# A change to a kernel

A Trainium2 kernel in raw Bass. Each change is traced through the code before it is run; then its result is given, and at the end why.

## The inputs

From the reference program:

~~~python
kernel_name = 'mk_conv_preact_d2_conv_nchw512_9f81dd'
~~~

The reference program's inputs, by name, type and shape:

~~~text
x: float32 [8, 512, 64, 64]
L0_conv_Wq: float32 [512, 512]
L0_conv_bq: float32 [512]
L0_conv_Wk: float32 [512, 512]
L0_conv_bk: float32 [512]
L0_conv_Wv: float32 [512, 512]
L0_conv_bv: float32 [512]
L1_conv_norm_g: float32 [512]
L1_conv_norm_b: float32 [512]
L1_conv_in_proj_w: float32 [512, 128]
L1_conv_conv_w: float32 [256, 4]
L1_conv_conv_b: float32 [256]
L1_conv_x_proj_w: float32 [40, 256]
L1_conv_dt_proj_w: float32 [256, 8]
L1_conv_dt_proj_b: float32 [256]
L1_conv_A_log: float32 [256, 16]
L1_conv_D_param: float32 [256]
L1_conv_out_proj_w: float32 [128, 256]
L1_conv_proj_w: float32 [512, 512]
L1_conv_proj_b: float32 [512]
L1_conv_skip_scale: float32 [1]
~~~

## The kernel

This version passes the check below. Parts that the changes do not touch are left out, as marked.

~~~python
import math
from contextlib import ExitStack
import concourse.bass as bass
from concourse import mybir
F32 = mybir.dt.float32
BF16 = mybir.dt.bfloat16
ALU = mybir.AluOpType
ACT = mybir.ActivationFunctionType
AX_X = mybir.AxisListType.X
LN_EXP_SET = "natural_log_exp_and_others"
BATCH = 8
CH = 512
HW = 64
L = HW * HW
P = 128
NCH = CH // P
D_INNER = 256
NH = D_INNER // P
NS = 16
TAPS = 4
DT_RANK = 8
T = 512
NT = L // T
HALO = TAPS - 1
POOL = 4
SS = POOL * POOL
NB = L // SS
GROUP = 16
EPS = 1e-5
SMALL = 1.0 / 64
CUBE = 3.0 ** -0.5
ATT_SCALE = float(CH) ** -0.5
STEPS = NCH * NS
ITEMS = NCH
RING_N = 4
B_ROWS = 8
C_ROWS = 4
SLICE_COLS = T // SS
POOL_U = (0, 1, 2, 7, 8)
NP_U = len(POOL_U)
ND_U = NS - NP_U
U_LEAD = 3
AHEAD = ((), (), (3,), (4, 5), (6,), (), (), (9,), (10,), (11,), (12,), (13,), (14,), (15,), (), ())
AHEAD_LATE = ((), (), (3,), (4,), (5, 6), (), (), (9,), (10,), (11,), (12,), (13,), (14,), (15,), (), ())
def block_ssm_kernel(nc, x, wqkv, bq, bk, bv, norm_g, norm_b, w_in, conv_w, conv_b, w_x, w_dt, dt_b,
                     a_log, d_param, w_out, w_proj, proj_b, skip, eye, group_mean, out):
    with ExitStack() as ctx:
        def sb(name, shape, dt=F32):
            return ctx.enter_context(nc.sbuf_tensor(name, shape, dt))
        def pb(name, shape):
            return ctx.enter_context(nc.psum_tensor(name, shape, F32))
        def sem(name):
            return ctx.enter_context(nc.semaphore(name))
        XR = sb("XR", [P, 3, NCH, T])
        XF, XE, XT = XR[:, 0], XR[:, 1], XR[:, 2]
        XN = sb("XN", [P, NCH, 516])
        YB = sb("YB", [P, NCH, T])
        LV = sb("LV", [P, NCH, T])
        LS = sb("LS", [P, NCH, T])
        RS = sb("RS", [P, T])
        RING = sb("RING", [P, 3 * RING_N, NH, T])
        U, H, G = (RING[:, RING_N * n:RING_N * (n + 1)] for n in range(3))
        BS = sb("BS", [P, B_ROWS, T])
        CS = sb("CS", [P, C_ROWS, T])
        ROWS = sb("ROWS", [2 * NS + DT_RANK, T])
        CROWS = nc.dram_tensor("bc_rows", [2, 2 * NS, T], F32).ap()
        XD = nc.dram_tensor("x1_slices", [NT, P, NCH, T], F32).ap()
        ITEM = sb("ITEM", [P, 7, NH, T])
        DT, XC, ZS, DTX = ITEM[:, 0:2], ITEM[:, 2:4], ITEM[:, 4:6], ITEM[:, 6]
        SK = sb("SK", [P, T])
        YZ = sb("YZ", [P, NH, T])
        EX = sb("EX", [P, NH, T])
        EM = sb("EM", [P, NH, T])
        HS = sb("HS", [P, NCH, NH, NS])
        O = sb("O", [P, NCH, NB])
        S4 = sb("S4", [P, NCH, T // POOL])
        XA = sb("XA", [P, NT, NCH, SLICE_COLS])
        XS = sb("XS", [P, NT, NCH, SLICE_COLS])
        WC = sb("WC", [P, TAPS, D_INNER])
        WZ = sb("WZ", [P, D_INNER])
        WX = sb("WX", [P, NH, 2 * NS + DT_RANK])
        WDT = sb("WDT", [2 * NS + DT_RANK, D_INNER])
        WO = sb("WO", [P, NH, P])
        WP = sb("WP", [P, NCH, CH])
        EYE = sb("EYE", [P, P])
        DD = sb("DD", [P, NH, P])
        MEAN = sb("MEAN", [P, P])
        GM = sb("GM", [P, P])
        AN = sb("AN", [P, NH, NS])
        COL = sb("COL", [P, 46])
        SM = sb("SM", [P, 80])
        ST = sb("ST", [P, NCH, NT, 6])
        SO = sb("SO", [P, NCH, 6])
        BQ, BK, BV = COL[:, 0:4], COL[:, 4:8], COL[:, 8:12]
        NG, NBI, PB = COL[:, 12:16], COL[:, 16:20], COL[:, 20:24]
        CB, DB, DP = COL[:, 24:26], COL[:, 26:28], COL[:, 28:30]
        SKIP, EPSC, BV16, PBF = COL[:, 30:31], COL[:, 31:32], COL[:, 32:36], COL[:, 36:40]
        NSMALL, ONESMALL, CUBE_SHIFT, ZERO, NLOGSMALL, LOGSMALL = (COL[:, n:n + 1] for n in range(40, 46))
        ring_flat = RING.rearrange("p a h t -> p (a h t)")
        XSN = ring_flat[:, 0:1024].rearrange("p (k n) -> p k n", k=NCH)
        OC = ring_flat[:, 1024:2048].rearrange("p (k n) -> p k n", k=NCH)
        XSC = ring_flat[:, 2048:3072].rearrange("p (k n) -> p k n", k=NCH)
        OXP = ring_flat[:, 3072:4096].rearrange("p (k n) -> p k n", k=NCH)
        XAN = ring_flat[:, 4096:5120].rearrange("p (k n) -> p k n", k=NCH)
        item_flat = ITEM.rearrange("p a h t -> p (a h t)")
        WQKV = item_flat[:, 0:3 * NCH * CH].rearrange("p (w k n) -> p w k n", w=3, k=NCH)
        lv_flat = LV.rearrange("p k t -> p (k t)")
        ls_flat = LS.rearrange("p k t -> p (k t)")
        Q = lv_flat[:, 0:1024].rearrange("p (k n) -> p k n", k=NCH)
        K = lv_flat[:, 1024:2048].rearrange("p (k n) -> p k n", k=NCH)
        VS = ls_flat[:, 0:1024].rearrange("p (m n) -> p m n", m=2)
        AT = ls_flat[:, 1024:1536].rearrange("p (m n) -> p m n", m=2)
        ATT = ls_flat[:, 1536:2048].rearrange("p (m n) -> p m n", m=2)
        MV = SM[:, 0:8].rearrange("p (k n) -> p k n", k=NCH)
        OV = SM[:, 8:16].rearrange("p (k n) -> p k n", k=NCH)
        DEV, GVAR, GLN, GRS, GSH, GRS16, GSH16 = (SM[:, 16 + 4 * n:20 + 4 * n] for n in range(7))
        MX, NMX, RSUM, RINV = (SM[:, 48 + 2 * n:50 + 2 * n] for n in range(4))
        COV, M1, V1 = (SM[:, 56 + 4 * n:60 + 4 * n] for n in range(3))
        A2, C2 = SM[:, 68:72], SM[:, 72:76]
        GSQ, GMS = SM[:, 76:80], SM[:, 48:52]
        DA = pb("DA", [P, NH, T])
        DTP = pb("DTP", [P, NH, T])
        YP = pb("YP", [P, NH, T])
        FL = pb("FL", [P, 2, T])
        FP, LP = FL[:, 0, :], FL[:, 1, :]
        SCORE = DTP[:, 0, :]
        da_att = DA.rearrange("p h (a n) -> p (h a) n", n=NB)
        yp_att = YP.rearrange("p h (a n) -> p (h a) n", n=NB)
        w_loaded, wqk_loaded, wv_loaded, x_pro_f, x_pro_e, x_pro_t, x_front, x_end, x_stat, x1_stored, stored = (
            sem(n) for n in ("w_loaded", "wqk_loaded", "wv_loaded", "x_pro_f", "x_pro_e", "x_pro_t", "x_front", "x_end", "x_stat",
                             "x1_stored", "stored"))
        wc_ready, wp_folded, dd_ready, logsmall_ready, an_exp, an_ready, pbf_ps, pbf_ready, mean_ready = (
            sem(n) for n in ("wc_ready", "wp_folded", "dd_ready", "logsmall_ready", "an_exp", "an_ready", "pbf_ps", "pbf_ready", "mean_ready"))
        u_dve, u_pool, dA_ready, scanned, g_ready, state_kept, g_summed = (
            sem(n) for n in ("u_dve", "u_pool", "dA_ready", "scanned", "g_ready", "state_kept", "g_summed"))
        rows_ready, rows_stored, capped = (sem(n) for n in ("rows_ready", "rows_stored", "capped"))
        b_landed = tuple(sem(f"b_landed_{n}") for n in range(B_ROWS // 2))
        c_landed = tuple(sem(f"c_landed_{n}") for n in range(C_ROWS // 2))
        (xi_ready, xi_copied, z_ready, xc_ready, zs_ready, skip_ready, dbc_ready, dtp_ready, relu_ready, e_ready,
         excess_ready, l_ready, small_ready, square_ready, poly_ready, large_ready, dt_begun, dt_ready, dtx_ready, dtx_copied,
         yz_ready, out_ready, yb_ready) = (
            sem(n) for n in ("xi_ready", "xi_copied", "z_ready", "xc_ready", "zs_ready", "skip_ready", "dbc_ready",
                             "dtp_ready", "relu_ready", "e_ready", "excess_ready", "l_ready", "small_ready",
                             "square_ready", "poly_ready", "large_ready", "dt_begun", "dt_ready", "dtx_ready", "dtx_copied", "yz_ready",
                             "out_ready", "yb_ready"))
        (x1_ready, v_ready, mu1_ready, cen1_ready, sq1_ready, var1_ready, log1_ready, rstd1_ready, scaled1, halo_kept,
         xn_ready) = (
            sem(n) for n in ("x1_ready", "v_ready", "mu1_ready", "cen1_ready", "sq1_ready", "var1_ready",
                             "log1_ready", "rstd1_ready", "scaled1", "halo_kept", "xn_ready"))
        (mu2_ready, cen2_ready, sq2_ready, var2_ready, log2_ready, rstd2_ready, yn_ready, proj_ready, final_ready) = (
            sem(n) for n in ("mu2_ready", "cen2_ready", "sq2_ready", "var2_ready", "log2_ready", "rstd2_ready",
                             "yn_ready", "proj_ready", "final_ready"))
        (s4_ready, stats_done, x_aggr, gmean_ready, dev_ready, gvar_ready, glog_ready, grstd_ready, gshift_ready,
         pooled_norm, q_ps, k_ps, v_ps, q_ready, k_ready, v_ready_att, score_ps, max_ready, negmax_ready, prob_exp,
         rsum_inv, prob_ready, probT_ps, probT_ready, o_ps, o_ready, o_stats, o_aggr, o_centred, xs_centred, cov_ready,
         moments_ready, state_zeroed, chain) = (
            sem(n) for n in ("s4_ready", "stats_done", "x_aggr", "gmean_ready", "dev_ready", "gvar_ready",
                             "glog_ready", "grstd_ready", "gshift_ready", "pooled_norm", "q_ps", "k_ps", "v_ps",
                             "q_ready", "k_ready", "v_ready_att", "score_ps", "max_ready", "negmax_ready", "prob_exp",
                             "rsum_inv", "prob_ready", "probT_ps", "probT_ready", "o_ps", "o_ready", "o_stats",
                             "o_aggr", "o_centred", "xs_centred", "cov_ready", "moments_ready", "state_zeroed", "chain"))
        block = ctx.enter_context(nc.Block())
        W_LOADS = 20
        CHAIN = 12
        def pool_u(n):
            return n // NS * NP_U + sum(1 for s in POOL_U if s <= n % NS)
        def dve_u(n):
            return n + 1 - pool_u(n)
        def slot(n):
            return n % RING_N
        def used(n):
            return RING_N
        def rows_count(i, q, groups):
            return 16 * (i * (NS // 2 // groups) + q // groups + 1)
        def late(j):
            return 1 if j == 3 else 0
        def proj_bank(o, tail=False):
            return FP if (o % 2 if tail else o == 2) else LP
        def tile_blocks(t):
            blocks = T // SS
            return O[:, :, bass.ds(t * blocks, blocks)].unsqueeze(3).broadcast_to([P, NCH, blocks, SS])
        @block.sync
        def _(sp):
            def x_slice(b, t):
                return x[b].rearrange("(k p) l -> p k l", p=P)[:, :, bass.ds(t * T, T)]
            def load_front(b, t):
                sp.dma_start(XF, x_slice(b, t)).then_inc(x_front, 16)
            def load_qkv(w, loaded):
                sp.dma_start(WQKV[:, w], wqkv[w].rearrange("(k p) n -> p k n", p=P)).then_inc(loaded, 16)
            def keep_x1(t, tile):
                sp.wait_ge(v_ready, tile + 1)
                sp.dma_start(XD[t], XF).then_inc(x1_stored, 16)
            def next_front(b, t, tile):
                sp.wait_ge(x1_stored, tile * 16 + 16)
                load_front(b, t)
            def load_end(t, tile, first=False):
                if not first:
                    sp.wait_ge(stored, tile * 16)
                sp.dma_start(XE, XD[t]).then_inc(x_end, 16)
            def store_end(b, t, tile):
                sp.wait_ge(final_ready, tile * NCH + NCH)
                sp.dma_start(out[b].rearrange("(k p) l -> p k l", p=P)[:, :, bass.ds(t * T, T)], XE).then_inc(stored, 16)
            def load_stat(b, t):
                sp.wait_ge(stats_done, b * NT + t)
                sp.dma_start(XT, x_slice(b, t)).then_inc(x_stat, 16)
            def store_rows(tile, i):
                sp.wait_ge(rows_ready, tile * ITEMS + i + 1)
                sp.dma_start(CROWS[i % 2], ROWS[0:2 * NS, :]).then_inc(rows_stored, 16)
            def load_c(tile, i, q, first=False):
                n = i * NS + 2 * q
                if not (first and q < 2):
                    sp.wait_ge(g_ready, tile * STEPS + (n - 2))
                at = 2 * q % C_ROWS
                sp.dma_start(CS[:, at:at + 2, :],
                             CROWS[i % 2, NS + 2 * q:NS + 2 * q + 2, :].rearrange("(o s) t -> o s t", o=1)
                             .broadcast_to([P, 2, T])).then_inc(c_landed[q % (C_ROWS // 2)], 16)
            def load_b(i, q):
                at = 2 * q % B_ROWS
                sp.dma_start(BS[:, at:at + 2, :],
                             CROWS[i % 2, 2 * q:2 * q + 2, :].rearrange("(o s) t -> o s t", o=1)
                             .broadcast_to([P, 2, T])).then_inc(b_landed[q % (B_ROWS // 2)], 16)
            def window(tile, w, after, first=False, front=True):
                for q in range(NS // 2):
                    load_c(tile, w, q, first=first)
                    if q < 6:
                        load_b(w, q + 2)
                    if front and q == 4:
                        store_rows(tile, w + 1)
                    if front and q == 6:
                        sp.wait_ge(rows_stored, tile * (16 * ITEMS) + 16 * (w + 2))
                    if front and q > 5:
                        load_b(w + 1, q - 6)
                    if q in after:
                        after[q]()
            def image(b, more=True):
                tile = b * NT
                def step(t, first=False, last=False):
                    at = tile + t
                    window(at, 2, {
                        **({0: lambda: load_stat(b + 1, t)} if more else {}),
                        **({} if first else {2: lambda: store_end(b, t - 1, at - 1)})})
                    window(at, 3, {
                        1: lambda: keep_x1(t + 1, at + 1),
                        **({4: lambda: next_front(b, t + 2, at + 1)} if not last else {}),
                        **({4: lambda: next_front(b + 1, 0, at + 1)} if last and more else {}),
                        **({4: lambda: sp.wait_ge(x1_stored, at * 16 + 32)} if last and not more else {})})
                    window(at, 4, {1: lambda: load_end(t, at, first=first)})
                    window(at, 5, {})
                store_rows(tile, 0)
                sp.wait_ge(rows_stored, b * (16 * ITEMS * NT) + 16)
                load_b(0, 0)
                load_b(0, 1)
# ... lines 253 to 299 left out
        def _(pe):
            def mm(*a, **k):
                return pe.matmul(*a, **k)
            def state_sum(tile, n, first=False):
                i, s = n // NS, n % NS
                if s == 0 and not first:
                    pe.wait_ge(yz_ready, tile * ITEMS + i)
                pe.wait_ge(g_ready, tile * STEPS + n + 1)
                for h in range(NH):
                    last = mm(YP[:, h, :], EYE[:, :], G[:, slot(n), h, :], start=(s == 0), stop=(s == NS - 1))
                last.then_inc(g_summed, 1)
            def d_term(i):
                for h in range(NH):
                    mm(YP[:, h, :], DD[:, h, :], XC[:, i % 2, h, :], start=False, stop=False)
            def xi_half(tile, i, h):
                for k in range(TAPS):
                    last = mm(FL[:, h, :], WC[:, k, h * P:(h + 1) * P], XN[:, i % ITEMS, k:k + T],
                              start=(k == 0), stop=(k == TAPS - 1))
                last.then_inc(xi_ready, 1)
            def z_both(tile, i):
                pe.wait_ge(xi_copied, tile * (2 * ITEMS) + 2 * i + 2)
                for h in range(NH):
                    last = mm(FL[:, h, :], WZ[:, h * P:(h + 1) * P], XN[:, i % ITEMS, HALO:HALO + T],
                              start=True, stop=True)
                last.then_inc(z_ready, 1)
            def dbc(tile, i):
                pe.wait_ge(xc_ready, tile * ITEMS + i + 1)
                pe.wait_ge(zs_ready, tile * ITEMS + i + 1)
                for h in range(NH):
                    last = mm(FP[0:2 * NS + DT_RANK, :], WX[:, h, :], XC[:, i % 2, h, :],
                              start=(h == 0), stop=(h == NH - 1))
                last.then_inc(dbc_ready, 1)
            def dt_proj(tile, i, h):
                if h == 0:
                    pe.wait_ge(rows_ready, tile * ITEMS + i + 1)
                else:
                    pe.wait_ge(relu_ready, tile * (2 * ITEMS) + 2 * i + 1)
                mm(FP[:, :], WDT[2 * NS:, h * P:(h + 1) * P], ROWS[2 * NS:, :],
                   start=True, stop=True).then_inc(dtp_ready, 1)
            def out_proj(tile, i):
                pe.wait_ge(yz_ready, tile * ITEMS + i + 1)
                for h in range(NH):
                    last = mm(LP[:, :], WO[:, h, :], YZ[:, h, :], start=(h == 0), stop=(h == NH - 1))
                last.then_inc(out_ready, 1)
            def channel_mean(src, ready, ks):
                for k in ks:
                    last = mm(LP[:, :], MEAN[:, :], src[:, k, :], start=(k == 0), stop=(k == NCH - 1))
                if k == NCH - 1:
                    last.then_inc(ready, 1)
            def proj(o, ks, tail=False):
                for k in ks:
                    last = mm(proj_bank(o, tail)[:, :], WP[:, k, o * P:(o + 1) * P], LS[:, k, :],
                              start=(k == 0), stop=(k == NCH - 1))
                if k == NCH - 1:
                    last.then_inc(proj_ready, 1)
            def front_left(tile, i):
                pe.wait_ge(relu_ready, tile * (2 * ITEMS) + 2 * i + 2)
            def xi_first(tile, i):
                pe.wait_ge(xn_ready, tile * ITEMS + i + 1)
                xi_half(tile, i, 0)
            def xi_second(tile, w, first, ln2):
                j = w % ITEMS
                ahead = tile + w // ITEMS
                if j in (0, 2) and not first:
                    pe.wait_ge(yb_ready, tile * ITEMS + w - 1)
                if j == 1 and ln2:
                    pe.wait_ge(log2_ready, ahead)
                if j == 2 and ln2:
                    pe.wait_ge(final_ready, (ahead - 1) * NCH + NCH)
                if j == 3:
                    pe.wait_ge(scaled1, ahead + 2)
                xi_half(tile, w + 1, 1)
            def window(tile, w, first=False, front=True, ln1=True, ln2=True):
                j = w % ITEMS
                d = late(j)
                ahead = tile + w // ITEMS
                for s in range(NS):
# ... lines 377 to 432 left out
                    if j == 2 and ln1:
# ... lines 434 to 442 left out
                        if s == 12:
                            channel_mean(LS, var1_ready, (2, 3))
                    if front and s == NS - 1 and j != 2:
                        front_left(tile, w + 1)
                        xi_first(tile, w + 2)
# ... lines 448 to 462 left out
                def values(m):
                    for k in range(NCH):
                        last = mm(FL[:, m, :], XSN[:, k, m * P:(m + 1) * P], WQKV[:, 2, k, :],
                                  start=(k == 0), stop=(k == NCH - 1))
                    return last
# ... lines 468 to 526 left out
                    last = mm(FL[:, 0, o:o + 1], WP[:, k, o * P:(o + 1) * P], NBI[:, k:k + 1],
                              start=(k == 0), stop=(k == NCH - 1), skip_group_check=True)
            last.then_inc(pbf_ps, 1)
            pe.wait_ge(pbf_ready, 1)
            pe.wait_ge(wp_folded, NCH)
            pe.wait_ge(wc_ready, TAPS)
            pe.wait_ge(dd_ready, NH)
            pe.wait_ge(mean_ready, 1)
            with pe.Fori(0, BATCH) as b:
                attention(b)
                first_front(b * NT)
                window(b * NT, 0, first=True, ln2=False)
                window(b * NT, 1, ln2=False)
                with pe.Fori(0, NT - 1) as t:
                    for w in range(2, 2 + ITEMS):
                        window(b * NT + t, w)
                window(b * NT + (NT - 1), 2, ln1=False)
                window(b * NT + (NT - 1), 3, ln1=False, front=False)
                last_end(b * NT + (NT - 1))
        @block.scalar
        def _(act):
            def step(tile, n, first=False):
                i, s = n // NS, n % NS
                if s == 0:
                    act.wait_ge(dt_ready, tile * ITEMS + i + 1)
                for h in range(NH):
                    if not (first and s == 0):
                        act.wait_ge(scanned, tile * (2 * STEPS) + (2 * n - 1 + h))
                    act.activation(DA[:, h, :], DT[:, i % 2, h, :], ACT.Exp,
                                   scale=AN[:, h, s:s + 1]).then_inc(dA_ready, 1)
                if not (first and s == 0):
                    keep_state(tile, n - 1)
            def keep_state(tile, n):
                i, s = n // NS, n % NS
                act.wait_ge(scanned, tile * (2 * STEPS) + 2 * (n + 1))
                act.activation(HS[:, i % ITEMS, :, s:s + 1], H[:, slot(n), :, T - 1:T], ACT.Copy).then_inc(state_kept, 1)
            def xi_copy(tile, i, h):
                act.wait_ge(xi_ready, tile * (2 * ITEMS) + 2 * i + h + 1)
                act.activation(XC[:, i % 2, h, :], FL[:, h, :], ACT.Identity, bias=CB[:, h:h + 1]).then_inc(xi_copied, 1)
            def silus(tile, i):
                act.wait_ge(xi_copied, tile * (2 * ITEMS) + 2 * i + 2)
                act.activation(XC[:, i % 2], XC[:, i % 2], ACT.Silu).then_inc(xc_ready, 1)
                act.wait_ge(z_ready, tile * ITEMS + i + 1)
                act.activation(ZS[:, i % 2], FL[:, :, :], ACT.Silu).then_inc(zs_ready, 1)
                act.preload_act_table_set(LN_EXP_SET)
            def rows_copy(tile, i, first=False):
                act.wait_ge(dbc_ready, tile * ITEMS + i + 1)
                if not first:
                    act.wait_ge(rows_stored, tile * (16 * ITEMS) + 16 * i)
                act.activation(ROWS[:, :], FP[0:2 * NS + DT_RANK, :], ACT.Copy).then_inc(rows_ready, 1)
            def dt_split(tile, i, h):
                act.wait_ge(dtp_ready, tile * (2 * ITEMS) + 2 * i + h + 1)
                act.activation(EM[:, h, :], FP[:, :], ACT.Abs, bias=DB[:, h:h + 1])
                act.activation(DT[:, i % 2, h, :], FP[:, :], ACT.Relu, bias=DB[:, h:h + 1]).then_inc(relu_ready, 1)
            def dt_exp(tile, i):
                act.wait_ge(relu_ready, tile * (2 * ITEMS) + 2 * i + 2)
                act.activation(EX[:, :, :], EM[:, :, :], ACT.Exp, scale=-1.0).then_inc(e_ready, 1)
            def dt_small(tile, i):
                act.activation(EM[:, :, :], EM[:, :, :], ACT.Relu, bias=LOGSMALL[:, 0:1]).then_inc(capped, 1)
                act.wait_ge(capped, tile * ITEMS + i + 1)
                act.activation(EM[:, :, :], EM[:, :, :], ACT.Exp, scale=-1.0,
                               bias=LOGSMALL[:, 0:1]).then_inc(small_ready, 1)
            def dt_excess(tile, i):
                act.wait_ge(e_ready, tile * ITEMS + i + 1)
                act.activation(EX[:, :, :], EX[:, :, :], ACT.Relu, bias=NSMALL).then_inc(excess_ready, 1)
            def dt_log(tile, i):
                act.wait_ge(excess_ready, tile * ITEMS + i + 1)
                act.activation(EX[:, :, :], EX[:, :, :], ACT.Ln, bias=ONESMALL).then_inc(l_ready, 1)
            def dt_large(tile, i):
                act.wait_ge(l_ready, tile * ITEMS + i + 1)
                act.activation(EX[:, :, :], EX[:, :, :], ACT.Identity, bias=NLOGSMALL).then_inc(large_ready, 1)
            def dt_square(tile, i, first=False):
                act.wait_ge(small_ready, tile * ITEMS + i + 1)
                if not first:
                    act.wait_ge(out_ready, tile * ITEMS + (i - 1))
                act.activation(YZ[:, :, :], EM[:, :, :], ACT.Square, bias=CUBE_SHIFT, scale=CUBE).then_inc(square_ready, 1)
            def dtx_copy(tile, i, first=False):
                act.wait_ge(dtx_ready, tile * ITEMS + i + 1)
                if not first:
                    act.wait_ge(u_dve, tile * (ND_U * ITEMS) + ND_U * i)
                act.activation(DTP[:, :, :], DTX[:, :, :], ACT.Copy).then_inc(dtx_copied, 1)
            def group_norm(ks, last=False):
                for k in ks:
                    done = act.activation(LV[:, k, :], XF[:, k, :], ACT.Identity, bias=C2[:, k:k + 1],
                                          scale=A2[:, k:k + 1])
                if last:
                    done.then_inc(v_ready, 1)
            def keep_halo():
                act.activation(XN[:, :, 0:HALO], XN[:, :, T:T + HALO], ACT.Copy).then_inc(halo_kept, 1)
            def apply_norm(v, ks):
                act.wait_ge(scaled1, v)
                act.wait_ge(halo_kept, v)
                for k in ks:
                    act.activation(XN[:, k, HALO:HALO + T], LV[:, k, :], ACT.Identity, bias=NBI[:, k:k + 1],
                                   scale=NG[:, k:k + 1]).then_inc(xn_ready, 1)
            def skip_term(tile, i):
                dst = SK[:, :] if i % ITEMS == 0 else YB[:, i % ITEMS, :]
                act.activation(dst, XN[:, i % ITEMS, HALO:HALO + T], ACT.Copy,
                               scale=SKIP[:, 0:1]).then_inc(skip_ready, 1)
            def square(cen, sq, v):
                act.wait_ge(cen, v)
                act.activation(LS[:, :, :], LV[:, :, :], ACT.Square).then_inc(sq, 1)
            def rstd(dst, var, log, done, v):
                act.wait_ge(var, v)
                act.activation(RS[:, :], LP[:, :], ACT.Ln, bias=EPSC[:, 0:1]).then_inc(log, 1)
                act.wait_ge(log, v)
                act.activation(dst, RS[:, :], ACT.Exp, scale=-0.5).then_inc(done, 1)
            def window(tile, w, first=False, front=True, ln1=True, ln2=True):
                j = w % ITEMS
                d = late(j)
                ahead = tile + w // ITEMS
                for s in range(NS):
                    step(tile, w * NS + s, first=first)
                    if front:
                        if s == 1 + d:
                            xi_copy(tile, w + 1, 0)
                        if s == 2 + d:
                            xi_copy(tile, w + 1, 1)
                        if s == 3 + d:
                            if not first:
                                act.wait_ge(yz_ready, tile * ITEMS + w)
                            silus(tile, w + 1)
                        if s == 5 + d:
                            rows_copy(tile, w + 1)
                        if s == 6 + d:
                            dt_split(tile, w + 1, 0)
                        if s == 7 + d:
                            dt_split(tile, w + 1, 1)
                            dt_exp(tile, w + 1)
                        if s == 8 + d:
                            dt_excess(tile, w + 1)
                            dt_log(tile, w + 1)
                        if s == 9 + d:
                            dt_large(tile, w + 1)
                            dt_small(tile, w + 1)
                        if s == 10 + d:
                            dt_square(tile, w + 1, first=first)
                        if s == 12:
                            if j == 0 and ln2:
                                act.wait_ge(cen2_ready, ahead)
                            skip_term(tile, w + 1)
                        if s == 13 + d:
                            dtx_copy(tile, w + 1)
                    if j == 0 and ln2 and s == 11:
                        square(cen2_ready, sq2_ready, ahead)
                    if j == 0 and ln2 and s == 15:
                        rstd(RS[:, :], var2_ready, log2_ready, rstd2_ready, ahead)
                    if j == 2 and ln1:
                        if s == 4:
                            act.wait_ge(x1_ready, ahead + 2)
                            group_norm((0, 1))
                        if s == 5:
                            group_norm((2, 3), last=True)
                        if s == 9:
                            square(cen1_ready, sq1_ready, ahead + 2)
                        if s == 13:
                            rstd(LP[:, :], var1_ready, log1_ready, rstd1_ready, ahead + 2)
                        if s == 15:
                            keep_halo()
                            apply_norm(ahead + 2, (0,))
                    if j == 3 and ln1:
                        if s == 0:
                            apply_norm(ahead + 2, (1,))
                        if s == 3:
                            apply_norm(ahead + 2, (2, 3))
            def attention(b):
                def group_rstd(n):
                    act.wait_ge(gvar_ready, b * 2 + n)
                    act.activation(GLN[:, :], FL[:, 1, 0:NCH], ACT.Ln, bias=EPSC[:, 0:1]).then_inc(glog_ready, 1)
                    act.wait_ge(glog_ready, b * 2 + n)
                    act.activation(GRS[:, :], GLN[:, :], ACT.Exp, scale=-0.5).then_inc(grstd_ready, 1)
# ... lines 698 to 738 left out
            def last_end(tile):
                keep_state(tile, STEPS - 1)
                square(cen2_ready, sq2_ready, tile + 1)
                rstd(RS[:, :], var2_ready, log2_ready, rstd2_ready, tile + 1)
            act.wait_ge(w_loaded, 16 * W_LOADS)
            act.preload_act_table_set(LN_EXP_SET)
            act.activation(AN[:, :, :], AN[:, :, :], ACT.Exp).then_inc(an_exp, 1)
            act.wait_ge(mean_ready, 8)
            act.activation(NLOGSMALL, ZERO, ACT.Ln, bias=ONESMALL).then_inc(logsmall_ready, 1)
# ... lines 748 to 751 left out
            with act.Fori(0, BATCH) as b:
# ... lines 753 to 759 left out
                window(b * NT + (NT - 1), 2, ln1=False)
                window(b * NT + (NT - 1), 3, ln1=False, front=False)
                last_end(b * NT + (NT - 1))
        @block.vector
        def _(dve):
            def make_u(tile, n, first=False):
                i, s = n // NS, n % NS
                if s not in POOL_U:
                    if s == min(set(range(NS)) - set(POOL_U)):
                        dve.wait_ge(dtx_copied, tile * ITEMS + i + 1)
                    if s % 2 == 0 or s - 1 in POOL_U:
                        q = s // 2
                        dve.wait_ge(b_landed[q % (B_ROWS // 2)],
                                    tile * rows_count(ITEMS - 1, NS // 2 - 1, B_ROWS // 2) + rows_count(i, q, B_ROWS // 2))
                    if not (first and n < used(n)):
                        dve.wait_ge(scanned, tile * (2 * STEPS) + 2 * (n - used(n) + 1))
                    dve.tensor_tensor(U[:, slot(n)], DTP[:, :, :], BS[:, s % B_ROWS, :].unsqueeze(1).broadcast_to([P, NH, T]),
                                      ALU.mult).then_inc(u_dve, 1)
            def make_ahead(tile, n, j, first=False):
                s = n % NS
                for m in (AHEAD_LATE if late(j) else AHEAD)[s]:
                    make_u(tile, n - s + m, first=first)
            def scan(tile, n, first=False):
                i, s = n // NS, n % NS
                if s in POOL_U:
                    dve.wait_ge(u_pool, tile * pool_u(STEPS - 1) + pool_u(n))
                else:
# ... lines 787 to 790 left out
                for h in range(NH):
                    dve.wait_ge(dA_ready, tile * (2 * STEPS) + (2 * n + h + 1))
                    dve.tensor_tensor_scan(H[:, slot(n), h, :], DA[:, h, :], U[:, slot(n), h, :],
                                           HS[:, i % ITEMS, h, s:s + 1], ALU.mult, ALU.add).then_inc(scanned, 1)
            def gate(tile, i):
                dve.wait_ge(g_summed, tile * STEPS + NS * (i + 1))
                dve.tensor_tensor(YZ[:, :, :], ZS[:, i % 2], YP[:, :, :], ALU.mult).then_inc(yz_ready, 1)
            def add_skip(tile, i):
                dve.wait_ge(out_ready, tile * ITEMS + i + 1)
                dve.wait_ge(skip_ready, tile * ITEMS + i + 1)
                skip_part = SK[:, :] if i % ITEMS == 0 else YB[:, i % ITEMS, :]
                dve.tensor_tensor(YB[:, i % ITEMS, :], skip_part, LP[:, :], ALU.add).then_inc(yb_ready, 1)
            def dt_poly(tile, i):
                dve.wait_ge(square_ready, tile * ITEMS + i + 1)
                dve.scalar_tensor_tensor(out=YZ[:, :, :], in0=YZ[:, :, :], scalar=13.0 / 16, in1=EM[:, :, :],
                                         op0=ALU.add, op1=ALU.mult).then_inc(poly_ready, 1)
            def centre(src, mu, done, v):
                dve.wait_ge(mu, v)
                dve.tensor_tensor(LV[:, :, :], src[:, :, :], LP[:, :].unsqueeze(1).broadcast_to([P, NCH, T]),
                                  ALU.subtract).then_inc(done, 1)
            def scale_norm(v):
                dve.wait_ge(rstd1_ready, v)
                dve.tensor_tensor(LV[:, :, :], LV[:, :, :], LP[:, :].unsqueeze(1).broadcast_to([P, NCH, T]),
                                  ALU.mult).then_inc(scaled1, 1)
            def finish(o, v, tail=False):
                if o == 0:
                    dve.wait_ge(x_end, v * 16 + 16)
                dve.wait_ge(proj_ready, v * NCH + (o + 1))
                dve.scalar_tensor_tensor(out=XE[:, o, :], in0=proj_bank(o, tail)[:, :], scalar=PBF[:, o:o + 1],
                                         in1=XE[:, o, :], op0=ALU.add, op1=ALU.add).then_inc(final_ready, 1)
            def slice_moments(t, src):
                for k in range(NCH):
                    dve.bn_stats(ST[:, k, bass.ds(t, 1), :].rearrange("p o n -> p (o n)"), src[:, k, :])
            def slice_rows(src):
                dve.tensor_reduce(S4.rearrange("p k n -> p (k n)"),
                                  src.rearrange("p k (n q) -> p (k n) q", q=POOL), AX_X, ALU.add).then_inc(s4_ready, 1)
            def slice_blocks(t, done):
                dve.wait_ge(s4_ready, done)
                dve.tensor_reduce(XS[:, bass.ds(t, 1)].rearrange("p o k n -> p (o k n)"),
                                  S4.rearrange("p k (n q) -> p (k n) q", q=POOL), AX_X, ALU.add)
                dve.tensor_reduce(XA[:, bass.ds(t, 1)].rearrange("p o k (h w) -> p (o k h) w", h=2),
                                  S4.rearrange("p k (h q w) -> p (k h) w q", h=2, q=POOL), AX_X,
                                  ALU.add).then_inc(stats_done, 1)
            def window(tile, w, t, image=None, first=False, front=True, ln1=True, ln2=True):
                j = w % ITEMS
                d = late(j)
                ahead = tile + w // ITEMS
                for s in range(NS):
                    n = w * NS + s
                    make_ahead(tile, n, j, first=first)
                    scan(tile, n, first=first)
                    if s == 2 + d and not first:
                        gate(tile, w - 1)
                    if s == 6 + d and not first:
                        add_skip(tile, w - 1)
                    if front:
                        if s == 10 + d:
                            dt_poly(tile, w + 1)
                    if j == 0 and ln2 and s == 9:
                        centre(YB, mu2_ready, cen2_ready, ahead)
                    if j == 1 and ln2:
                        for at, o in ((8, 0), (11, 1), (13, 2), (15, 3)):
                            if s == at:
                                finish(o, ahead - 1)
                    if j == 2 and ln1:
                        if s == 8:
                            centre(LV, mu1_ready, cen1_ready, ahead + 2)
                        if s == 14:
                            scale_norm(ahead + 2)
                    if j == 3 and image is not None:
                        if s == 3:
                            dve.wait_ge(x_stat, (image * NT + t) * 16 + 16)
                            slice_moments(t, XT)
                        if s == 9:
                            slice_rows(XT)
                        if s == 12:
                            slice_blocks(t, (image + 1) * NT + t + 1)
            def attention(b):
                def group_moments(n, mean, var, scale, shift):
                    dve.wait_ge(gmean_ready, b * 2 + n)
                    dve.tensor_tensor(DEV[:, :], mean, FL[:, 0, 0:NCH], ALU.subtract).then_inc(chain, 1)
                    link()
                    dve.tensor_tensor(GSQ[:, :], DEV[:, :], DEV[:, :], ALU.mult).then_inc(chain, 1)
                    link()
                    dve.tensor_tensor(GVAR[:, :], GSQ[:, :], var, ALU.add).then_inc(dev_ready, 1)
                    dve.wait_ge(grstd_ready, b * 2 + n)
                    dve.tensor_copy(scale, GRS[:, :]).then_inc(chain, 1)
                    link()
                    dve.scalar_tensor_tensor(out=shift, in0=FL[:, 0, 0:NCH], scalar=-1.0, in1=GRS[:, :],
                                             op0=ALU.mult, op1=ALU.mult).then_inc(gshift_ready, 1)
                    dve.wait_ge(gshift_ready, b * 2 + n)
                links = [0]
                def link():
                    links[0] += 1
                    dve.wait_ge(chain, b * CHAIN + links[0])
# ... lines 886 to 894 left out
                group_moments(1, GMS[:, :], MV[:, :, 1], GRS16[:, :], GSH[:, :])
                dve.tensor_scalar(GRS16[:, :], GRS16[:, :], 1.0 / SS, None, ALU.mult).then_inc(chain, 1)
                dve.tensor_scalar(GSH16[:, :], GSH[:, :], float(SS), None, ALU.mult).then_inc(chain, 1)
                links[0] += 1
                link()
# ... lines 900 to 909 left out
                dve.wait_ge(max_ready, b + 1)
                dve.tensor_scalar(NMX[:, :], MX[:, :], -ATT_SCALE, None, ALU.mult).then_inc(negmax_ready, 1)
                dve.wait_ge(prob_exp, b + 1)
                dve.reciprocal(RINV[:, :], RSUM[:, :]).then_inc(rsum_inv, 1)
# ... lines 914 to 922 left out
                for k in range(NCH):
                    last = dve.tensor_scalar(XSC[:, k, :].rearrange("p (t n) -> p t n", t=NT), XS[:, :, k, :], 1.0 / SS,
                                             MV[:, k, 0:1], ALU.mult, ALU.subtract)
                last.then_inc(xs_centred, 1)
                for k in range(NCH):
# ... lines 928 to 934 left out
                dve.wait_ge(xs_centred, b + 1)
                dve.tensor_tensor(OXP[:, :, :], OC[:, :, :], XSC[:, :, :], ALU.mult).then_inc(chain, 1)
                link()
                dve.tensor_reduce(COV[:, :], OXP[:, :, :], AX_X, ALU.add).then_inc(cov_ready, 1)
                dve.tensor_tensor(M1[:, :], MV[:, :, 0], OV[:, :, 0], ALU.add).then_inc(chain, 1)
                dve.wait_ge(cov_ready, b + 1)
                dve.scalar_tensor_tensor(out=V1[:, :], in0=COV[:, :], scalar=2.0 / NB, in1=MV[:, :, 1],
                                         op0=ALU.mult, op1=ALU.add).then_inc(chain, 1)
                links[0] += 1
                link()
                dve.tensor_tensor(V1[:, :], V1[:, :], OV[:, :, 1], ALU.add).then_inc(moments_ready, 1)
                dve.wait_ge(moments_ready, b + 1)
                group_moments(2, M1[:, :], V1[:, :], A2[:, :], C2[:, :])
                assert links[0] == CHAIN
            def first_front(tile, image):
                dve.wait_ge(x_front, tile * 16 + 16)
                xt = XF.rearrange("p k (m q) -> p k m q", q=SS)
                dve.tensor_tensor(xt, xt, tile_blocks(0), ALU.add).then_inc(x1_ready, 1)
                centre(LV, mu1_ready, cen1_ready, tile + 1)
                scale_norm(tile + 1)
                dt_poly(tile, 0)
                dve.wait_ge(state_zeroed, image + 1)
            def last_end(tile):
                gate(tile, ITEMS - 1)
                add_skip(tile, ITEMS - 1)
                centre(YB, mu2_ready, cen2_ready, tile + 1)
                for o in range(NCH):
                    finish(o, tile, tail=True)
# ... lines 963 to 977 left out
            dve.memset(CUBE_SHIFT, -0.75 * CUBE).then_inc(mean_ready, 1)
            dve.tensor_scalar(BV16, BV, float(SS), None, ALU.mult).then_inc(mean_ready, 1)
            for h in range(NH):
                dve.tensor_scalar(DD[:, h, :], EYE[:, :], DP[:, h:h + 1], None, ALU.mult).then_inc(dd_ready, 1)
            taps = YB[:, 1:3, :].rearrange("p a b -> p (a b)").rearrange("p (k e) -> p k e", k=TAPS)
            for k in range(TAPS):
                dve.tensor_tensor(WC[:, k, :], YB[:, 0, 0:D_INNER], taps[:, k, :], ALU.mult).then_inc(wc_ready, 1)
            dve.wait_ge(an_exp, 1)
            dve.tensor_scalar(AN[:, :, :], AN[:, :, :], -1.0, None, ALU.mult).then_inc(an_ready, 1)
            dve.wait_ge(pbf_ps, 1)
            dve.tensor_tensor(PBF, PB, FL[:, 0, 0:NCH], ALU.add).then_inc(pbf_ready, 1)
            for k in range(NCH):
                dve.tensor_scalar(WP[:, k, :], WP[:, k, :], NG[:, k:k + 1], None, ALU.mult).then_inc(wp_folded, 1)
            dve.wait_ge(wc_ready, TAPS)
            dve.wait_ge(pbf_ready, 1)
            dve.wait_ge(wp_folded, NCH)
            def image(b, more=True):
# ... lines 995 to 1002 left out
                window(b * NT + (NT - 1), 2, NT - 1, ln1=False)
                window(b * NT + (NT - 1), 3, NT - 1, image=coming, ln1=False, front=False)
                last_end(b * NT + (NT - 1))
                dve.wait_ge(g_summed, (b + 1) * (NT * STEPS))
# ... lines 1007 to 1012 left out
        @block.gpsimd
        def _(pool):
            def make_u(tile, n, first=False):
                i, s = n // NS, n % NS
                q = s // 2
                pool.wait_ge(b_landed[q % (B_ROWS // 2)],
                             tile * rows_count(ITEMS - 1, NS // 2 - 1, B_ROWS // 2) + rows_count(i, q, B_ROWS // 2))
                if s == POOL_U[0]:
                    pool.wait_ge(dtx_ready, tile * ITEMS + i + 1)
                if not (first and n < used(n)):
                    pool.wait_ge(scanned, tile * (2 * STEPS) + 2 * (n - used(n) + 1))
                pool.tensor_tensor(U[:, slot(n)], DTX[:, :, :], BS[:, s % B_ROWS, :].unsqueeze(1).broadcast_to([P, NH, T]),
                                   ALU.mult).then_inc(u_pool, 1)
            def out_state(tile, n, first=False):
                i, s = n // NS, n % NS
                if s % 2 == 0:
                    q = s // 2
                    pool.wait_ge(c_landed[q % (C_ROWS // 2)],
                                 tile * rows_count(ITEMS - 1, NS // 2 - 1, C_ROWS // 2) + rows_count(i, q, C_ROWS // 2))
                if not (first and n < used(n)):
                    pool.wait_ge(g_summed, tile * STEPS + (n - used(n) + 1))
                pool.wait_ge(scanned, tile * (2 * STEPS) + 2 * (n + 1))
                pool.tensor_tensor(G[:, slot(n)], H[:, slot(n)], CS[:, s % C_ROWS, :].unsqueeze(1).broadcast_to([P, NH, T]),
                                   ALU.mult).then_inc(g_ready, 1)
            def dt_first(tile, i):
                pool.wait_ge(large_ready, tile * ITEMS + i + 1)
                pool.tensor_tensor(DT[:, i % 2], DT[:, i % 2], EX[:, :, :], ALU.add).then_inc(dt_begun, 1)
            def dt_sum(tile, i):
                pool.wait_ge(dt_begun, tile * ITEMS + i + 1)
                pool.wait_ge(poly_ready, tile * ITEMS + i + 1)
                pool.tensor_tensor(DT[:, i % 2], DT[:, i % 2], YZ[:, :, :], ALU.add).then_inc(dt_ready, 1)
            def dt_x(tile, i):
                pool.wait_ge(dt_ready, tile * ITEMS + i + 1)
                pool.tensor_tensor(DTX[:, :, :], DT[:, i % 2], XC[:, i % 2], ALU.mult).then_inc(dtx_ready, 1)
            def normalise(v):
                pool.wait_ge(rstd2_ready, v)
                pool.tensor_tensor(LS[:, :, :], LV[:, :, :], RS[:, :].unsqueeze(1).broadcast_to([P, NCH, T]),
                                   ALU.mult).then_inc(yn_ready, 1)
            def add_attention(t, tile):
                pool.wait_ge(x_front, tile * 16 + 16)
                xt = XF.rearrange("p k (m q) -> p k m q", q=SS)
                pool.tensor_tensor(xt, xt, tile_blocks(t), ALU.add).then_inc(x1_ready, 1)
            def window(tile, w, t, first=False, front=True, ln1=True, ln2=True):
                j = w % ITEMS
                ahead = tile + w // ITEMS
                for s in range(NS):
                    n = w * NS + s
                    if (n + U_LEAD) % NS in POOL_U and (front or s < NS - U_LEAD):
                        make_u(tile, n + U_LEAD, first=first)
                    out_state(tile, n, first=first)
                    if s == 1 and j == 1 and ln2:
                        normalise(ahead)
                    if s == 0 and j == 2 and ln1:
                        add_attention(t + (w // ITEMS + 1), ahead + 1)
                    if front:
                        if s == 9 + late(j):
                            dt_first(tile, w + 1)
                        if s == 10 + late(j):
                            dt_sum(tile, w + 1)
                        if s == 11 + late(j):
                            dt_x(tile, w + 1)
            with pool.Fori(0, BATCH) as b:
                dt_first(b * NT, 0)
                dt_sum(b * NT, 0)
                dt_x(b * NT, 0)
                for n in range(U_LEAD):
                    if n in POOL_U:
                        make_u(b * NT, n, first=True)
                window(b * NT, 0, 0, first=True)
                window(b * NT, 1, 0, ln2=False)
                with pool.Fori(0, NT - 1) as t:
                    for w in range(2, 2 + ITEMS):
                        window(b * NT + t, w, t)
                window(b * NT + (NT - 1), 2, 0, ln1=False)
                window(b * NT + (NT - 1), 3, 0, front=False)
                normalise(b * NT + NT)
INPUTS = {
    "x": (BATCH, CH, L), "wqkv": (3, CH, CH), "bq": (P, NCH), "bk": (P, NCH), "bv": (P, NCH), "norm_g": (P, NCH),
    "norm_b": (P, NCH), "w_in": (P, 2 * D_INNER), "conv_w": (TAPS, D_INNER), "conv_b": (P, NH),
    "w_x": (D_INNER, 2 * NS + DT_RANK), "w_dt": (DT_RANK, D_INNER), "dt_b": (P, NH), "a_log": (D_INNER, NS),
    "d_param": (P, NH), "w_out": (D_INNER, P), "w_proj": (CH, CH), "proj_b": (P, NCH), "skip": (1, 1),
    "eye": (P, P), "group_mean": (P, P),
}
def kernel(**inputs):
    import numpy as np
    import concourse.bacc as bacc
    from concourse.bass_utils import run_bass_kernel_spmd
    a = {k: np.asarray(v) for k, v in inputs.items()}
    def columns(v):
        return v.reshape(-1, P).T
# ... lines 1103 to 1119 left out
    for name, shape in INPUTS.items():
        arrays[f"in_{name}"] = np.ascontiguousarray(laid_out[name])
        assert arrays[f"in_{name}"].shape == shape
        aps[name] = nc.dram_tensor(f"in_{name}", shape, F32, kind="ExternalInput").ap()
    out = nc.dram_tensor("out", (BATCH, CH, L), F32, kind="ExternalOutput").ap()
# ... lines 1125 to 1128 left out
~~~

## The check

Each version is built for the chip and then run in the instruction-level simulator with its race detector on. The run must end, and the outputs must be finite and agree with the reference within bounds. A version can fail by a data race, a semaphore race, a deadlock, NaN or inf, wrong values, a read of memory that it has not written, or a refusal by the build. The simulator fills memory that was never written with NaN and refuses most reads of bytes that still belong to an earlier tile.

## Change 1, to the kernel above

~~~diff
--- before.py
+++ after.py
@@ -88,7 +88,7 @@
         GM = sb("GM", [P, P])
         AN = sb("AN", [P, NH, NS])
         COL = sb("COL", [P, 46])
-        SM = sb("SM", [P, 80])
+        SM = sb("SM", [P, 82])
         ST = sb("ST", [P, NCH, NT, 6])
         SO = sb("SO", [P, NCH, 6])
         BQ, BK, BV = COL[:, 0:4], COL[:, 4:8], COL[:, 8:12]
@@ -548,7 +548,7 @@
             def step(tile, n, first=False):
                 i, s = n // NS, n % NS
                 if s == 0:
-                    act.wait_ge(dt_ready, tile * ITEMS + i + 1)
+                    act.wait_ge(dt_ready, tile * (16 * ITEMS) + 16 * (i + 1))
                 for h in range(NH):
                     if not (first and s == 0):
                         act.wait_ge(scanned, tile * (2 * STEPS) + (2 * n - 1 + h))
@@ -665,7 +665,7 @@
                             if j == 0 and ln2:
                                 act.wait_ge(cen2_ready, ahead)
                             skip_term(tile, w + 1)
-                        if s == 13 + d:
+                        if s == 14 + d:
                             dtx_copy(tile, w + 1)
                     if j == 0 and ln2 and s == 11:
                         square(cen2_ready, sq2_ready, ahead)
@@ -1034,15 +1034,12 @@
                 pool.wait_ge(scanned, tile * (2 * STEPS) + 2 * (n + 1))
                 pool.tensor_tensor(G[:, slot(n)], H[:, slot(n)], CS[:, s % C_ROWS, :].unsqueeze(1).broadcast_to([P, NH, T]),
                                    ALU.mult).then_inc(g_ready, 1)
-            def dt_first(tile, i):
-                pool.wait_ge(large_ready, tile * ITEMS + i + 1)
-                pool.tensor_tensor(DT[:, i % 2], DT[:, i % 2], EX[:, :, :], ALU.add).then_inc(dt_begun, 1)
-            def dt_sum(tile, i):
-                pool.wait_ge(dt_begun, tile * ITEMS + i + 1)
-                pool.wait_ge(poly_ready, tile * ITEMS + i + 1)
-                pool.tensor_tensor(DT[:, i % 2], DT[:, i % 2], YZ[:, :, :], ALU.add).then_inc(dt_ready, 1)
+            def dt_first(i):
+                pool.dma_start(DT[:, i % 2], EX[:, :, :], accum_op=ALU.add).then_inc(dt_begun, 16)
+            def dt_sum(i):
+                pool.dma_start(DT[:, i % 2], YZ[:, :, :], accum_op=ALU.add).then_inc(dt_ready, 16)
             def dt_x(tile, i):
-                pool.wait_ge(dt_ready, tile * ITEMS + i + 1)
+                pool.wait_ge(dt_ready, tile * (16 * ITEMS) + 16 * (i + 1))
                 pool.tensor_tensor(DTX[:, :, :], DT[:, i % 2], XC[:, i % 2], ALU.mult).then_inc(dtx_ready, 1)
             def normalise(v):
                 pool.wait_ge(rstd2_ready, v)
@@ -1054,26 +1051,40 @@
                 pool.tensor_tensor(xt, xt, tile_blocks(t), ALU.add).then_inc(x1_ready, 1)
             def window(tile, w, t, first=False, front=True, ln1=True, ln2=True):
                 j = w % ITEMS
+                d = late(j)
                 ahead = tile + w // ITEMS
                 for s in range(NS):
                     n = w * NS + s
-                    if (n + U_LEAD) % NS in POOL_U and (front or s < NS - U_LEAD):
+                    u_ahead = (n + U_LEAD) % NS in POOL_U and (front or s < NS - U_LEAD)
+                    if u_ahead and not (d and s == 13):
                         make_u(tile, n + U_LEAD, first=first)
+                    if front and s == 9 + d:
+                        pool.wait_ge(large_ready, tile * ITEMS + w + 2)
+                    if front and s == 11 + d:
+                        pool.wait_ge(dt_begun, tile * (16 * ITEMS) + 16 * (w + 2))
+                        pool.wait_ge(poly_ready, tile * ITEMS + w + 2)
                     out_state(tile, n, first=first)
                     if s == 1 and j == 1 and ln2:
                         normalise(ahead)
                     if s == 0 and j == 2 and ln1:
                         add_attention(t + (w // ITEMS + 1), ahead + 1)
                     if front:
-                        if s == 9 + late(j):
-                            dt_first(tile, w + 1)
-                        if s == 10 + late(j):
-                            dt_sum(tile, w + 1)
-                        if s == 11 + late(j):
+                        if s == 9 + d:
+                            dt_first(w + 1)
+                        if s == 11 + d:
+                            dt_sum(w + 1)
+                        if s == 12 + d:
                             dt_x(tile, w + 1)
+                    if u_ahead and d and s == 13:
+                        make_u(tile, n + U_LEAD, first=first)
             with pool.Fori(0, BATCH) as b:
-                dt_first(b * NT, 0)
-                dt_sum(b * NT, 0)
+                pool.wait_ge(large_ready, b * (NT * ITEMS) + 1)
+                pool.memset(SM[:, 80:81], 0.0)
+                dt_first(0)
+                pool.wait_ge(dt_begun, b * (16 * NT * ITEMS) + 16)
+                pool.wait_ge(poly_ready, b * (NT * ITEMS) + 1)
+                pool.memset(SM[:, 80:81], 0.0)
+                dt_sum(0)
                 dt_x(b * NT, 0)
                 for n in range(U_LEAD):
                     if n in POOL_U:
~~~

### Trace

1. Hunks, in diff order.
- `SM` grows from 80 to 82 columns.
- ACT `step`: the wait on `dt_ready` at s == 0 goes from 1 per item to 16 per item.
- ACT `window`: `dtx_copy` moves from s == 13 + d to 14 + d (`DTX`, `DTP`, `dtx_copied`).
- Pool: `dt_first` and `dt_sum` become accumulating `dma_start` calls on `DT`, reading `EX` and `YZ`; `dt_begun` and `dt_ready` rise by 16. The waits leave the bodies. `dt_x` waits in units of 16.
- Pool `window`: waits are placed before `out_state` at s = 9+d and 11+d; dt_sum is at 11+d, dt_x at 12+d; `make_u` at s = 13 with d = 1 comes after dt_x.
- Pool prologue: waits plus memsets of `SM[:, 80:81]`.

2. Is there space? In bytes per partition: XR 24576, XN 8256, YB/LV/LS 24576, RS 2048, RING 49152, BS 16384, CS 8192, ROWS 2048, ITEM 28672, SK 2048, YZ/EX/EM 12288, HS 512. Subtotal 178752. Then O 4096, S4 2048, XA and XS 8192, WC 4096, WZ 1024, WX 320, WDT 1024, WO 1024, WP 8192, EYE 512, DD 1024, MEAN and GM 1024, AN 128, COL 184, SM 328, ST 768, SO 96 add 34080. The total is 212832 against 208 KiB = 212992. Rounding each to 32 bytes takes COL to 192 and SM to 352: 212864. It fits, by 128 bytes.

3. Are the operands legal? `DT[:, i % 2]`, `EX` and `YZ` are each [P, 2, 512] F32 in SBUF, with no cast. The Trainium skill's DMA page ties per-element accumulate to the GpSimd-issued path, and `pool.dma_start(..., accum_op=ALU.add)` is on it. Each partition has 1024 contiguous elements, under the 2048-element limit given for the accumulate unit. `SM[:, 80:81]` lies outside every printed SM view (the last, GSQ, ends at 80), and nothing printed reads it.

4. Semaphore counts. Item i of a tile adds 16 to each of `dt_begun` and `dt_ready`, four items per tile. Prologue of image b: prior total is b*32*16, so the wait for `b * (16 * NT * ITEMS) + 16` needs exactly item 0. Window w = 0 makes item 1: `16 * (w + 2)` = 32. Window 5 in the loop makes item 6: tile*64 + 112, seven items from the tile base. Window 2 at the last tile makes item 3: 64; window 3 has `front=False` and makes none. ACT at n = 16, i = 1 wants 32. All agree.

5. Could two DMAs share a semaphore in flight and meet a wait partly? `dt_sum` follows the wait for all of `dt_begun`; `dt_x` waits for all of `dt_ready` before Pool can reach the next item. So each semaphore has at most one DMA outstanding, and each wait names the full multiple of 16, the only value that the skill says means landed.

6. Removed waits. `dt_first` lost `large_ready`, and `dt_sum` lost `dt_begun` and `poly_ready`. In `window`, `pool.wait_ge(large_ready, tile * ITEMS + w + 2)` comes before `out_state` in the same s = 9+d trip, hence before the DMA in Pool's stream; target w+2 is item w+1 plus one. The other two come before `out_state` at 11+d, before `dt_sum(w + 1)`. The prologue has all three. Does `large_ready` cover the Relu write of DT? `dt_exp` waits for both `relu_ready` counts before the e, excess, l, large chain, so yes. Two accumulates on DT cannot overlap, because of the `dt_begun` wait.

7. Can EX be overwritten while the DMA reads it? The next writer is `dt_exp` at ACT s = 7+d of the next window. ACT passed `dt_ready` at s == 0 of that window, and that count follows a DMA issued after Pool saw `dt_begun`. In the prologue, item 1's `dt_exp` in window 0 follows the wait for 16. Ordered.

8. Can YZ be overwritten under dt_sum? First trip: item 0's YZ is rewritten by `dt_square(tile, 1, first=True)`, which has no `out_ready` wait, but ACT has waited `dt_ready` at window 0, s == 0. Middle trip: dt_sum(w+1) runs in window w, and `gate(tile, w)` writes YZ in window w+1 after `g_summed` ≥ 16*(w+1). That needs `out_state` 15 of window w, which Pool issues after `dt_x` waited `dt_ready` at s = 12 or 13. Closed by that wait.

9. Does an earlier Pool wait deadlock? At s = 9+d Pool now wants `large_ready` before out_state(9+d). ACT reaches `dt_large` after step(9+d), which needs scan 8+d; Pool has issued out_state through 8+d and made u 7 and 8 at s = 4 and 5. PE's place for `dt_proj` is left out, but ACT needs its result at s = 7+d, before dA for 8+d exists, so it cannot depend on out_state(8+d) in a version that ends. The `poly_ready` wait before out_state(11+d) stands right behind out_state(10+d), the old place of dt_sum.

10. Does make_u for step 0 precede DTX? For d = 0, dt_x is at s = 12 and make_u at s = 13. For d = 1 both are at 13, and the trailing `if u_ahead and d and s == 13` runs after dt_x, so the `dtx_ready` wait can be met. dt_x overwrites DTX after make_u 7 and 8, at s = 4 and 5 on the same Pool partitions; the older reader `dtx_copy` preceded `dtx_copied` and the scans Pool has waited for.

11. `dtx_copy` at 14 + d reaches 15 at most, inside range(16). It needs dt_x (Pool out_state 12 or 13, so scan 13 at most) and `u_dve` 11*(w+1). The last DVE u, 15, is made at s = 13 by both AHEAD tables. ACT has issued step 14 or 15, so nothing circular arises. DVE needs the copy for u 3 at s = 2 of the next window, and `dtx_copied` holds it. DTP is written only after its DVE readers counted out.

12. The memsets write the same column twice on Pool with no semaphore between. Each Q7 core rewrites its own 16 partitions and starts its share of the later instruction after finishing the earlier one, as the skill's GPSIMD page puts it. No reader exists, so this is at most a formality.

13. WQKV covers ITEM's first 6144 floats, DT included. The waits of its next load are in left-out lines; both DMAs have landed before Pool's later `g_ready`, so the end-of-image order is no weaker than for the old tensor ops.

14. No fault follows from the printed lines. The riskiest access is the DMA read of YZ and EX outside Pool's own order, closed by `dt_x`'s `dt_ready` wait and ACT's wait at s == 0. The sum order in F32 is unchanged. The forecast is a pass, with some doubt left over how the detector treats accumulating DMAs and the repeated memset.

Verdict before the run: it passes the check (chance of passing: 77 in 100).

### Result

The version was refused by the build.

~~~text
AssertionError: ran out of SBUF while allocating tensor SO (dt.float32[128, 4, 6]); need 96B, have 64B (base=229280, top=229344)
  line 1136, in kernel: block_ssm_kernel(nc, out=out, **aps)
  line 93, in block_ssm_kernel: SO = sb("SO", [P, NCH, 6])
  line 49, in sb: return ctx.enter_context(nc.sbuf_tensor(name, shape, dt))
~~~

## Trying a fix

The build says `SO` needs 96 bytes per partition and has 64: 229344 minus the base 229280. Step 2 compared its sum with 208 KiB, but the message's top is the real limit. Change 1 widened `SM` from 80 to 82 columns, from 320 to 328 bytes; padded to 32 bytes, that takes 352. Without those 32 the base is 229248, and `SO` ends at exactly 229344: the kernel had no byte to spare. A repair has to find the Pool memsets a column that takes no further 32-byte unit. `COL` has 46 columns, 184 bytes, padded to 192, so a 47th makes 188 and costs nothing. No printed view reaches `COL[:, 46:47]`. An existing `SM` column would instead clash with its statistics. `SM` returns to 80 columns.

~~~diff
--- before.py
+++ after.py
@@ -88,6 +88,6 @@
         GM = sb("GM", [P, P])
         AN = sb("AN", [P, NH, NS])
-        COL = sb("COL", [P, 46])
-        SM = sb("SM", [P, 82])
+        COL = sb("COL", [P, 47])
+        SM = sb("SM", [P, 80])
         ST = sb("ST", [P, NCH, NT, 6])
         SO = sb("SO", [P, NCH, 6])
@@ -1080,9 +1080,9 @@
             with pool.Fori(0, BATCH) as b:
                 pool.wait_ge(large_ready, b * (NT * ITEMS) + 1)
-                pool.memset(SM[:, 80:81], 0.0)
+                pool.memset(COL[:, 46:47], 0.0)
                 dt_first(0)
                 pool.wait_ge(dt_begun, b * (16 * NT * ITEMS) + 16)
                 pool.wait_ge(poly_ready, b * (NT * ITEMS) + 1)
-                pool.memset(SM[:, 80:81], 0.0)
+                pool.memset(COL[:, 46:47], 0.0)
                 dt_sum(0)
                 dt_x(b * NT, 0)
~~~

`COL` stays at 192 padded bytes and `SM` returns to 320, so `SO` should start at 229248 and end at the top, 229344. The new column overlaps no printed view; a left-out access to the whole of `COL` would be a new risk, though an unlikely one. The refusal came before any run, so the accumulating DMAs, their counts of 16 and the later `dtx_copy` remain untested. Their printed waits hold, which favours a pass. Chance of passing: 77 in 100.

The patched version failed with a data race.

~~~text
RaceCondition: Single-core race (core 0)
WRITE(COL) without proper synchronization with prior op WRITE(COL) which is Pool instruction #5, but this WRITE is only synchronized with Pool instructions through #4.
Prior Instruction I-9118 :  PL Memset wait:S[large_ready]>=R[Pool_tmp_9115] out=[dt.float32@COL_set+46:[[47, 128], [1, 1]]] mode=Const constant=0 
Current Instruction I-9126 :  PL Memset wait:S[poly_ready]>=R[Pool_tmp_9115] out=[dt.float32@COL_set+46:[[47, 128], [1, 1]]] mode=Const constant=0 
~~~

### A second try, on top of the first

The first fault is gone: `SO` is allocated and the kernel is simulated. Another fault that the refusal hid now shows, one that step 12 passed as a formality. The memset behind `poly_ready` (I-9126) writes `COL+46` again, which the memset behind `large_ready` (I-9118, Pool instruction #5) wrote. Its waits reach Pool instructions only through #4: `dt_begun` counts the DMA, and neither memset raises a semaphore. Change 1 brought both in, aimed at one column. With both memsets kept, a repair has to order the two writes or part them. Nothing reads the value, so parting them needs no semaphore: `COL` with 48 columns is exactly its padded 192 bytes, and the second memset takes column 47. From one image to the next, each column's earlier write precedes Pool operations whose counts Pool later waits through, as `dtx_ready`.

~~~diff
--- before.py
+++ after.py
@@ -88,5 +88,5 @@
         GM = sb("GM", [P, P])
         AN = sb("AN", [P, NH, NS])
-        COL = sb("COL", [P, 47])
+        COL = sb("COL", [P, 48])
         SM = sb("SM", [P, 80])
         ST = sb("ST", [P, NCH, NT, 6])
@@ -1084,5 +1084,5 @@
                 pool.wait_ge(dt_begun, b * (16 * NT * ITEMS) + 16)
                 pool.wait_ge(poly_ready, b * (NT * ITEMS) + 1)
-                pool.memset(COL[:, 46:47], 0.0)
+                pool.memset(COL[:, 47:48], 0.0)
                 dt_sum(0)
                 dt_x(b * NT, 0)
~~~

The two memsets of one prologue no longer share bytes, and the next image's memsets come after a full window chain that includes later Pool completions. 48 columns are 192 bytes, so the space total is unchanged. What remains is whatever the early stop hid: the accumulating DMAs on `DT`, their reads of `EX` and `YZ`, and left-out lines. The printed waits cover these, so a pass is likelier than not. Chance of passing: 77 in 100.

The patched version passed the check.

The run confirms that `SO` fits and that no race remains between the two memsets; the patched version was not run on a chip. The patch cures the fault and gives up nothing of change 1, though no run tested its two memsets apart from the rest. Nothing printed reads either column, so parting the two writes answers the check's demand for order and mends no wrong value. Try 1's "An existing `SM` column would instead clash" is false for columns 44 to 47, which no printed view covers. They would likely serve too, as far as left-out lines leave them alone.

## Why change 1 failed

The tensors of a partition must fit below the allocator's top, each size rounded up to 32 bytes. The sizes come from the code, the limit from the build, and the rounding is inferred from both. Before change 1 the last tensor ended exactly at the top. The second rule is the race detector's: two Pool writes to the same bytes need an order that it can follow, even though both are on one engine. The starting kernel had no such pair here.

On a chip. The build refuses this version, so no program exists and nothing reaches a chip.

The trace in hindsight. Step 2 went wrong at "It fits, by 128 bytes." Its total of 212864 is right, and so is its rounding. Its limit, "208 KiB = 212992", is not: the Trainium skill's SBUF page says only ≈208 KiB, and the trace took that as exact to the byte. The tensors ahead of `SO` sum to 212768, so the base of 229280 starts the count at 16512 and leaves room for 212832. That is 160 bytes less than assumed, and the spare 128 becomes a shortage of 32.

Step 12 went wrong at "this is at most a formality". What it says of the cores and of the missing reader stands, but the check asks for order between the two writes and failed the first patched version on them. Step 14 did name the repeated memset as a doubt; it left none for space. Its "No fault follows from the printed lines" falls with step 12, since both memsets and the missing order between them are in printed lines.

The counts in steps 4, 10 and 11 hold on recount. The patched version passed with the accumulating DMAs, their waits and the later `dtx_copy` in place, so the run bears out the ordering of change 1 for the check.

To carry over. When a change widens an SBUF tensor in a kernel that already fills nearly all of a partition, add up the rounded sizes and do not treat the page's ≈208 KiB as a byte-exact limit. A margin of a few hundred bytes is an open risk of refusal, and even two scratch columns can use it up. Give two scratch writes different bytes, or an order the check can follow, even when both are on one engine and nothing reads them.
